# A change to a kernel

A Trainium2 kernel in Tile. Each change is traced through the code before it is run; then its result is given, and at the end why.

## The inputs

From the reference program:

~~~python
kernel_name = 'mk_conv_seq_d2_conv_nhwc64_677f05'
~~~

The reference program's inputs, by name, type and shape:

~~~text
x: float32 [4, 256, 256, 64]
L0_conv_g1: float32 [64]
L0_conv_b1: float32 [64]
L0_conv_g2: float32 [64]
L0_conv_b2: float32 [64]
L0_conv_w_te: float32 [64, 128]
L0_conv_b_te: float32 [128]
L0_conv_w_fc: float32 [256, 256]
L0_conv_b_fc: float32 [256]
L0_conv_w_tp: float32 [128, 64]
L0_conv_b_tp: float32 [64]
L0_conv_w_fe: float32 [64, 128]
L0_conv_b_fe: float32 [128]
L0_conv_w_dw: float32 [3, 3, 1, 128]
L0_conv_b_dw: float32 [128]
L0_conv_w_fp: float32 [128, 64]
L0_conv_b_fp: float32 [64]
L1_conv_w_real: float32 [64, 128, 128]
L1_conv_w_imag: float32 [64, 128, 128]
~~~

## The kernel

This version passes the check below. Parts that the changes do not touch are left out, as marked.

~~~python
from contextlib import ExitStack
from itertools import zip_longest
from types import SimpleNamespace
import numpy as np
import concourse.bass as bass
import concourse.tile as tile
from concourse import mybir
from concourse.masks import make_identity
from concourse._compat import with_exitstack
F32 = mybir.dt.float32
AF = mybir.ActivationFunctionType
ALU = mybir.AluOpType
AX = mybir.AxisListType
PSUM = bass.MemoryType.PSUM
DRAM = bass.MemoryType.DRAM
P = 128
N = 256
C = 64
HID = 128
KERNEL = 25
EPS = 1e-3
NPOS = float(N * N)
def _tables():
    n = np.arange(N)
    ang = 2.0 * np.pi * (np.outer(n, n) % N) / N
    cos, sin = np.cos(ang), np.sin(ang)
    fold = lambda m: m.reshape(2, P, -1).transpose(1, 0, 2).reshape(P, -1)
    kh = np.concatenate([np.arange(0, P, 2), np.arange(1, P, 2)])
    dh = np.concatenate([cos[:P, kh], -sin[:P, kh]], axis=1)
# ... lines 30 to 33 left out
    ihi[0] = 0.5 * cos[P, :P] / NPOS
    left = KERNEL - 1 - (KERNEL - 1) // 2
    avg = np.zeros((N, N))
    for t in range(N):
        for s in range(t - left, t - left + KERNEL):
            avg[t, min(max(s, 0), N - 1)] += 1.0 / KERNEL
    rest = np.eye(N) - avg
    fr, fi = cos[:P] @ rest, -sin[:P] @ rest
    icr, ici = 2.0 * cos[:P] / N, -2.0 * sin[:P] / N
    icr[0] *= 0.5
    taps = np.arange(9)
    dy, dx = taps // 3, taps % 3
    off_h = np.zeros((9, N))
    off_h[dy == 0, 0] = 1.0
    off_h[dy == 2, N - 1] = 1.0
    first = np.maximum(off_h, (dx == 0)[:, None])
    last = np.maximum(off_h, (dx == 2)[:, None])
    rows = off_h[:, [0, N - 1] * 4]
    edge = np.zeros((P, 2 * N + 8))
    edge[:9] = np.concatenate([first, last, rows], axis=1)
    by_parity = lambda m: np.concatenate([m[:P, 0::2], m[:P, 1::2]], axis=1)
    back = lambda m: np.concatenate([m[0::2, :P], m[1::2, :P]], axis=1)
    parts = {
        "dh": dh,
        "cw": by_parity(cos),
        "sw": by_parity(sin),
        "nsw": by_parity(-sin),
        "ci": back(cos),
        "si": back(sin),
        "nsi": back(-sin),
        "ihr": ihr,
        "ihi": ihi,
        "edge": edge,
        "f1": np.concatenate([fr, fi], axis=1),
        "f2": np.concatenate([-fi, fr], axis=1),
        "icr": icr,
        "ici": ici,
        "avgT": fold(avg.T),
    }
    cols, at = {}, 0
    for name, m in parts.items():
        cols[name] = (at, at + m.shape[1])
        at += m.shape[1]
    return np.concatenate(list(parts.values()), axis=1).astype(np.float32), cols
_TABLES, _COLS = _tables()
_L0_END = _COLS["ihi"][1]
_L1_START = _COLS["edge"][1]
@with_exitstack
def conv_seq_kernel(ctx: ExitStack, tc: tile.TileContext, a: dict, tables: bass.AP, out: bass.AP):
    nc = tc.nc
    x = a["x"]
    B = x.shape[0]
    consts = ctx.enter_context(tc.tile_pool(name="consts", bufs=1))
    psum = ctx.enter_context(tc.tile_pool(name="psum", bufs=8, space=PSUM))
    shared = ctx.enter_context(tc.tile_pool(name="shared", bufs=1))
    spill = ctx.enter_context(tc.tile_pool(name="spill", bufs=3, space=DRAM))
    spill1 = ctx.enter_context(tc.tile_pool(name="spill1", bufs=1, space=DRAM))
    def bank(name):
        return psum.tile([P, 512], F32, tag="bank", name=name)
    def column(ap):
        return ap.rearrange("(p o) -> p o", o=1)
    def row(ap):
        return ap.rearrange("(o n) -> o n", o=1)
    def const(shape, name):
        return consts.tile(shape, F32, tag=name, name=name)
    SW = 16
    x2_d = spill1.tile([B, N, N // SW, C, SW], F32, tag="x2_d", name="x2_d")
    tab = const([P, _L0_END], "tab")
    nc.sync.dma_start(tab, tables[:, :_L0_END])
    def table(name):
        return tab[:, _COLS[name][0] : _COLS[name][1]]
    halves = lambda name: table(name).rearrange("p (k n) -> p k n", k=2)
    dh, cw, sw, nsw = halves("dh"), halves("cw"), halves("sw"), halves("nsw")
    ci, si, nsi = halves("ci"), halves("si"), halves("nsi")
    ihr, ihi = table("ihr"), table("ihi")
    ident = const([P, P], "ident")
    make_identity(nc, ident)
# ... lines 111 to 126 left out
    with tc.tile_pool(name="prep", bufs=1) as prep:
        def load(shape, name, src):
            t = prep.tile(shape, F32, tag=name, name=name)
            nc.sync.dma_start(t, src)
            return t
# ... lines 132 to 141 left out
        centre = prep.tile([P, P], F32, tag="centre", name="centre")
# ... lines 143 to 146 left out
        w_teg = prep.tile([C, HID], F32, tag="w_teg", name="w_teg")
        nc.vector.tensor_scalar(w_teg, w_te, g1, None, ALU.mult)
        ps = bank("ps_teT")
        nc.tensor.matmul(ps[:, :C], w_teg, centre[:C, :C], start=True, stop=True)
        w_tegT = prep.tile([HID, C], F32, tag="w_tegT", name="w_tegT")
        nc.vector.tensor_copy(w_tegT, ps[:, :C])
        ps = bank("ps_wp")
# ... lines 154 to 158 left out
        ps = bank("ps_dc")
# ... lines 160 to 164 left out
        w_fe = prep.tile([P, HID], F32, tag="w_fe", name="w_fe")
        g2 = prep.tile([P, 1], F32, tag="g2", name="g2")
        for par in range(2):
# ... lines 168 to 178 left out
        w_feg = prep.tile([P, HID], F32, tag="w_feg", name="w_feg")
        nc.vector.tensor_scalar(w_feg, w_fe, g2, None, ALU.mult)
        ps = bank("ps_feg")
        nc.tensor.matmul(ps[:, :HID], centre, w_feg, start=True, stop=True)
        nc.vector.tensor_copy(w_feg, ps[:, :HID])
        w_dwh = prep.tile([P, 3, 4, HID], F32, tag="w_dwh", name="w_dwh")
# ... lines 185 to 187 left out
        w_mid = prep.tile([P, 3, HID], F32, tag="w_mid", name="w_mid")
        w_sum = prep.tile([P, 3, HID], F32, tag="w_sum", name="w_sum")
# ... lines 190 to 193 left out
        for dst, lo, dx in (
            (wc_main[0:C, 0], 0, 1),
            (wc_main[C:P, 0], C, 2),
            (wc_main[0:C, 1], 0, 0),
            (wc_main[C:P, 1], C, 1),
            (wc_half[0:C], 0, 2),
# ... lines 200 to 205 left out
        ps = bank("ps_b9")
# ... lines 207 to 209 left out
        b9 = prep.tile([9, HID], F32, tag="b9", name="b9")
        nc.vector.tensor_tensor(b9, b_fe9, ps[0:9, :HID], ALU.add)
        r_edge = prep.tile([9, HID], F32, tag="r_edge", name="r_edge")
        nc.vector.scalar_tensor_tensor(r_edge, b9, -1.0, w_dw, ALU.mult, ALU.mult)
        edge = load([9, 2 * N + 8], "edge", tables[0:9, _L0_END:_L1_START])
        ps = bank("ps_ec")
        nc.tensor.matmul(ps, r_edge, edge[:, 0 : 2 * N], start=True, stop=True)
        nc.vector.tensor_copy(edge_cols.rearrange("p e n -> p (e n)"), ps)
        ps = bank("ps_er")
        nc.tensor.matmul(ps[:, 0:8], r_edge, edge[:, 2 * N :], start=True, stop=True)
        nc.vector.tensor_copy(edge_rows.rearrange("p j e -> p (j e)"), ps[:, 0:8])
        ps = bank("ps_w9")
        nc.tensor.transpose(ps[:, 0:9], w_dw, ident[0:9, 0:9])
        sum9 = prep.tile([P, 1], F32, tag="sum9", name="sum9")
        nc.vector.tensor_reduce(sum9, ps[:, 0:9], AX.X, ALU.add)
        ps = bank("ps_bfe")
        nc.tensor.matmul(ps[:, 0:1], w_fe[0:C], b2, start=True, stop=True)
        bp = prep.tile([P, 1], F32, tag="bp", name="bp")
        nc.vector.tensor_scalar(bp, ps[:, 0:1], b_fe, sum9, ALU.add, ALU.mult)
        nc.vector.tensor_tensor(b_conv, bp, b_dw, ALU.add)
    def statistics(pool, src, name):
        n = src.shape[1]
        sq = shared.tile([P, n, C], F32, tag="sq", name=f"sq_{name}")
        total = pool.tile([P, n], F32, tag="total", name=f"total_{name}")
        var = pool.tile([P, n], F32, tag="var", name=f"var_{name}", bufs=3)
        squares = pool.tile([P, n], F32, tag="squares", name=f"squares_{name}")
        nc.scalar.activation(sq, src, AF.Square)
        nc.vector.tensor_reduce(total, src, AX.X, ALU.add)
        nc.vector.scalar_tensor_tensor(var, total, -1.0 / C, total, ALU.mult, ALU.mult)
        nc.vector.tensor_reduce(squares, sq, AX.X, ALU.add)
        nc.vector.scalar_tensor_tensor(var, var, C * EPS, squares, ALU.add, ALU.add)
        return var
    def scale(pool, src, dst, var, name):
        n = src.shape[1]
        rstd = pool.tile([P, n], F32, tag="rstd", name=f"rstd_{name}")
        nc.gpsimd.tensor_tensor(rstd, var, minus_half.to_broadcast([P, n]), ALU.pow)
        nc.gpsimd.tensor_tensor(dst, src, rstd.unsqueeze(2).to_broadcast([P, n, C]), ALU.mult)
    y_ds, u_ds = {}, {}
    def forward_h(pool):
        WH = 4
        NCH = P // WH
        flat = lambda t: t.rearrange("p t f w c -> p (t f w) c")
        chunks, var = {}, {}
        def load(j):
            b, q = divmod(j, NCH)
            xt = pool.tile([P, 2, 2, WH, C], F32, tag="xt", name=f"xt_{j}", bufs=3)
            for hf in range(2):
                w0 = hf * P + q * WH
                nc.sync.dma_start(
                    xt[:, :, hf],
                    x[b, :, w0 : w0 + WH, :].rearrange("(t p) w c -> p t w c", p=P),
                )
            chunks[j] = xt
        def measure(j):
            var[j] = statistics(pool, flat(chunks[j]), f"{j}")
        def norm(j):
            xt = flat(chunks[j])
            scale(pool, xt, xt, var.pop(j), f"{j}")
        def halves(j):
            xt = chunks[j]
            xb = pool.tile([P, 2, 2, WH, C], F32, tag="xb", name=f"xb_{j}", bufs=1)
            for i, op in enumerate((ALU.add, ALU.subtract)):
                nc.vector.tensor_tensor(xb[:, :, i], xt[:, :, 0], xt[:, :, 1], op)
            for i, op in enumerate((ALU.add, ALU.subtract)):
                nc.vector.tensor_tensor(xt[:, i], xb[:, 0], xb[:, 1], op)
        def transform(j):
            b, q = divmod(j, NCH)
            if q == 0:
                y_ds[b] = spill.tile([P, N, 2, C], F32, tag="y_d", name=f"y_d_{b}")
            xt = chunks.pop(j)
            yt = pool.tile([P, 2, WH, 2, C], F32, tag="yt", name=f"yt_{j}")
            for m in range(2):
                ps = bank(f"ps_y_{j}_{m}")
                for i in range(2):
                    nc.tensor.matmul(
                        ps[i * C : (i + 1) * C],
                        dh[:, m, i * C : (i + 1) * C],
                        xt[:, i].rearrange("p f w c -> p (f w c)"),
                        start=True,
                        stop=True,
                    )
                nc.scalar.copy(
                    yt[:, :, :, m, :], ps.rearrange("p (f w c) -> p f w c", f=2, c=C)
                )
            for par in range(2):
                w0 = par * P + q * WH
                nc.sync.dma_start(y_ds[b][:, w0 : w0 + WH], yt[:, par])
        return SimpleNamespace(
            load=load, measure=measure, norm=norm, halves=halves, transform=transform
        )
    def spectral(pool):
        KG, ZS = 4, 1
        NG = P // KG
        groups, per_group = {}, {}
        def load_group(j):
            b, g = divmod(j, NG)
            yb = pool.tile([P, 2, KG, 2 * C], F32, tag="yb", name=f"yb_{j}")
            for t in range(2):
                nc.sync.dma_start(
                    yb[:, t],
                    y_ds[b][g * KG : (g + 1) * KG, t * P : (t + 1) * P].rearrange(
                        "k p r c -> p k (r c)"
                    ),
                )
            groups[j] = yb
        def begin(j):
            yb = groups[j]
            blocks = [(yb, k) for k in range(KG)]
            if j % NG == 0:
                yr = pool.tile([P, 2, 2, 2 * C], F32, tag="yr", name=f"yr_{j}", bufs=1)
                nc.vector.memset(yr[:, :, :, C:], 0.0)
                nc.vector.tensor_copy(
                    yr[:, :, :, 0:C],
                    yb[:, :, 0, :].rearrange("p t (j c) -> p t j c", j=2),
                )
                blocks = [(yr, 0), (yr, 1)] + blocks[1:]
            zt = pool.tile([P, 2, 2, KG, C], F32, tag="zt", name=f"zt_{j}")
            groups[j] = zt
            per_group[j] = [blocks[i : i + 2] for i in range(0, len(blocks), 2)]
        prs = []
        for j in range(B * NG):
            slot = 0
            count = KG // 2 + (j % NG == 0)
            for i in range(count):
                prs.append({"g": j, "i": i, "n": f"{j}_{i}", "special": j % NG == 0 and i == 0})
                prs[-1]["last"] = i == count - 1
                prs[-1]["slot"] = slot
                slot += 1 if prs[-1]["special"] else 2
        def transform_full(pr):
            if pr["i"] == 0 and pr["g"] + 1 < B * NG:
                load_group(pr["g"] + 1)
            pr["blocks"] = per_group[pr["g"]][pr["i"]]
            ps = bank(f"ps_x_{pr['n']}")
            pr["todo"] = [
                (ps[:, j * N + t * P : j * N + (t + 1) * P], blk[:, t, k, :], t)
                for j, (blk, k) in enumerate(pr["blocks"])
                for t in range(2)
            ]
            pr["ps"] = ps
            for i, (dst, y, t) in enumerate(pr["todo"]):
                nc.tensor.matmul(dst, y, cw[:, t, :], start=i == 0, stop=False)
        def transform_half(pr):
            todo = pr.pop("todo")
            for i, (dst, y, t) in enumerate(todo):
                last = i == len(todo) - 1
                nc.tensor.matmul(dst[0:C], y[:, C:], sw[:, t, :], start=False, stop=last)
                nc.tensor.matmul(dst[C:], y[:, 0:C], nsw[:, t, :], start=False, stop=last)
            xs = pool.tile([P, 2, N], F32, tag="xs", name=f"xs_{pr['n']}")
            nf = len(pr["blocks"]) * N
            nc.scalar.copy(xs.rearrange("p j n -> p (j n)")[:, :nf], pr.pop("ps")[:, :nf])
            pr["xs"] = xs
            if pr["last"] and pr["g"] + 1 < B * NG:
                begin(pr["g"] + 1)
        def mix(pr):
            nf = len(pr["blocks"]) * N
            rhs = pr["xs"].rearrange("p j n -> p (j n)")[:, :nf]
            gts, res = [], []
            for half in range(2):
                cols = slice(half * HID, (half + 1) * HID)
                n = f"{pr['n']}_{half}"
                pss = [bank(f"ps_p_{n}_{r}") for r in range(2)]
                for r, ps in enumerate(pss):
                    rows = slice(r * C, (r + 1) * C)
                    nc.tensor.matmul(
                        ps[:, :nf],
                        wp[rows, cols],
                        rhs[rows],
                        start=True,
                        stop=r == 1 or not pr["special"],
                    )
                if pr["special"]:
                    nc.tensor.matmul(
                        pss[0][:, 0:1], w_fc[:, 0, cols], v_dc, start=False, stop=True
                    )
                gt = pool.tile([P, 2, 512], F32, tag=f"g{half}", name=f"g_{n}")
                nc.scalar.copy(gt[:, 1, :nf], pss[1][:, :nf])
                gts.append(gt)
                res.append(pss[0][:, :nf])
            pr["gts"], pr["nf"], pr["re"] = gts, nf, res
        def both(pr):
            nf = pr["nf"]
            for gt, re in zip(pr["gts"], pr.pop("re")):
                for i, op in enumerate((ALU.add, ALU.subtract)):
                    nc.vector.tensor_tensor(gt[:, i, :nf], re, gt[:, 1, :nf], op)
        def activate(pr):
            for half, gt in enumerate(pr["gts"]):
                g = gt[:, :, : pr["nf"]]
                nc.scalar.activation(g, g, AF.Gelu, bias=b_fc[:, half : half + 1])
        def fold(pr):
            for half, gt in enumerate(pr["gts"]):
                g = gt[:, :, : pr["nf"]]
                eng, op = ((nc.vector, ALU.add), (nc.gpsimd, ALU.subtract))[half]
                eng.tensor_tensor(g[:, 0], g[:, 0], g[:, 1], op)
            pr["d"] = [gt[:, 0] for gt in pr["gts"]]
        def project(pr):
            dr, di = pr["d"]
            ps = bank(f"ps_z_{pr['n']}")
            if pr["special"]:
                nf = N
                first = slice(0, N), slice(N, 2 * N)
                parts = (
                    ((w_tp, dr[:, first[0]]), (nw_tp, di[:, first[1]])),
                    ((w_tp, di[:, first[0]]), (w_tp, dr[:, first[1]])),
                )
                for r, terms in enumerate(parts):
                    for i, (w, d) in enumerate(terms):
                        nc.tensor.matmul(
                            ps[r * C : (r + 1) * C, :nf], w, d, start=i == 0, stop=i == 1 and r == 1
                        )
                    if r == 0:
                        nc.tensor.matmul(ps[0:C, 0:1], b_tp, at_dc, start=False, stop=True)
            else:
                nf = pr["nf"]
                for r, d in enumerate((dr, di)):
                    nc.tensor.matmul(
                        ps[r * C : (r + 1) * C, :nf], w_tp, d[:, :nf], start=True, stop=True
                    )
            zs = pool.tile([P, 512], F32, tag="zs", name=f"zs_{pr['n']}", bufs=ZS)
            nc.scalar.copy(zs[:, :nf], ps[:, :nf])
            pr["zs"] = zs[:, :nf]
        def turn(pr):
            zt, zs = groups[pr["g"]], pr["zs"]
            nf = zs.shape[1]
            ps = bank(f"ps_zt_{pr['n']}")
            for i in range(nf // P):
                nc.tensor.transpose(ps[:, i * P : (i + 1) * P], zs[:, i * P : (i + 1) * P], ident)
            nb = nf // N
            nc.scalar.copy(
                zt.rearrange("p t r k c -> p k (t r) c")[:, pr["slot"] : pr["slot"] + nb],
                ps[:, :nf].rearrange("p (j q c) -> p j q c", j=nb, c=C),
            )
        def back_w(pr):
            if not pr["last"]:
                return
            b, g = divmod(pr["g"], NG)
            if g == 0:
                u_ds[b] = spill.tile([P, N, 2, C], F32, tag="u_d", name=f"u_d_{b}")
            zt = groups.pop(pr["g"])
            ut = pool.tile([P, 2, KG, 2, C], F32, tag="ut", name=f"ut_{pr['g']}")
            pss = []
            for t in range(2):
                ps = bank(f"ps_u_{pr['g']}_{t}")
                for r, tbs in enumerate(((ci, nsi), (si, ci))):
                    for ri, tb in enumerate(tbs):
                        nc.tensor.matmul(
                            ps[:, r * KG * C : (r + 1) * KG * C],
                            tb[:, t, :],
                            zt[:, t, ri].rearrange("p k c -> p (k c)"),
                            start=ri == 0,
                            stop=ri == 1,
                        )
                pss.append(ps)
            even, odd = (ps.rearrange("p (r k c) -> p r k c", r=2, c=C) for ps in pss)
            u0, u1 = (ut[:, wt].rearrange("p k r c -> p r k c") for wt in range(2))
            nc.scalar.copy(u0, even)
            nc.vector.tensor_tensor(u1, u0, odd, ALU.subtract)
            nc.vector.tensor_tensor(u0, u0, odd, ALU.add)
            for wt in range(2):
                nc.sync.dma_start(
                    u_ds[b][g * KG : (g + 1) * KG, wt * P : (wt + 1) * P].rearrange(
                        "k p r c -> p k (r c)"
                    ),
                    ut[:, wt].rearrange("p k r c -> p k (r c)"),
                )
        def of(f):
            return lambda i: f(prs[i]) if 0 <= i < len(prs) else None
        return SimpleNamespace(
            load=load_group,
            begin=begin,
            xc=of(transform_full),
            xh=of(transform_half),
            mix=of(mix),
            both=of(both),
            activate=of(activate),
            fold=of(fold),
            project=of(project),
            turn=of(turn),
            back_w=of(back_w),
        )
    def convolution(pool):
        W = 8
        NCH = N // W
        TD, XN, FS = 4, 1, 2
        NP = W // 2
        x1s, ucs, var, xns, ts, ends, stores, gs, left = {}, {}, {}, {}, {}, {}, {}, {}, {}
        rows = lambda t: t.rearrange("p t w c -> p (t w) c")
        name = lambda j: f"c_{j[0]}_{j[1]}"
        def load_u(j):
            b, q = j
            ucs[j] = pool.tile([P, W, 2, C], F32, tag="uc", name=f"uc_{name(j)}")
            nc.sync.dma_start(ucs[j], u_ds[b][:, q * W : (q + 1) * W])
        def load_x(j):
            b, q = j
            x1s[j] = pool.tile([P, 2, W, C], F32, tag="x1", name=f"x1_{name(j)}", bufs=6)
            nc.sync.dma_start(
                x1s[j], x[b, :, q * W : (q + 1) * W, :].rearrange("(t p) w c -> p t w c", p=P)
            )
        def back_h(j):
            uc = ucs.pop(j)
            pss = [bank(f"ps_s_{name(j)}_{i}") for i in range(2)]
            for r, tb in enumerate((ihr, ihi)):
                for i in range(2):
                    nc.tensor.matmul(
                        pss[i],
                        tb[i * C : (i + 1) * C],
                        uc[i * C : (i + 1) * C, :, r, :],
                        start=r == 0,
                        stop=r == 1,
                    )
            left["s", j] = [ps.rearrange("p (w c) -> p w c", c=C) for ps in pss]
        def residual(j):
            x1, (se, so) = x1s[j], left.pop(("s", j))
            nc.vector.tensor_tensor(
                x1, x1, se.unsqueeze(1).to_broadcast([P, 2, W, C]), ALU.add
            )
            for t, op in enumerate((ALU.add, ALU.subtract)):
                nc.vector.tensor_tensor(x1[:, t], x1[:, t], so, op)
        def measure(j):
            var[j] = statistics(pool, rows(x1s[j]), name(j))
        def norm(j):
            xns[j] = pool.tile([P, 2, W, C], F32, tag="xn", name=f"xn_{name(j)}", bufs=XN)
            scale(pool, rows(x1s[j]), rows(xns[j]), var.pop(j), name(j))
        tt = pool.tile([P, NP, N + 2], F32, tag="tt", name="tt", bufs=1)
        nc.vector.memset(tt[:, :, 0 : N + 2 : N + 1], 0.0)
        def to_channels(jj):
            xn = xns.pop(jj)
            for j in range(0, NP, 2):
                ps = bank(f"ps_t_{name(jj)}_{j}")
                for i in range(2):
                    for t in range(2):
                        nc.tensor.transpose(
                            ps[:, i * N + t * P : i * N + (t + 1) * P],
                            xn[:, t, 2 * (j + i) : 2 * (j + i) + 2, :].rearrange(
                                "p w c -> p (w c)"
                            ),
                            ident,
                        )
                nc.scalar.copy(
                    tt[:, j : j + 2, 1 : N + 1], ps.rearrange("p (j h) -> p j h", j=2)
                )
        def row_sums(j):
            td = pool.tile([P, 4, NP, P], F32, tag="td", name=f"td_{name(j)}", bufs=TD)
            by_row = lambda lo: tt[:, :, lo : lo + N].rearrange("p j (i r) -> p r j i", r=2)
            for r, k in ((0, 0), (1, 3)):
                nc.vector.tensor_tensor(
                    td[:, k], by_row(0)[:, r], by_row(2)[:, r], ALU.subtract
                )
            even, odd = by_row(1)[:, 0], by_row(1)[:, 1]
            nc.vector.tensor_tensor(td[:, 1], odd, even, ALU.add)
            nc.vector.tensor_tensor(td[:, 2], odd, even, ALU.subtract)
            ts[j] = td
        def beside(j, par):
            b, q = j
            got = ((0, q - 1, NP - 1, 1), (1, q, 0, NP - 1)) if par == 0 else (
                (0, q, 1, NP - 1), (NP - 1, q + 1, 0, 1)
            )
            return [(s, ts[b, k], at, n) for s, k, at, n in got if 0 <= k < NCH]
# ... lines 567 to 595 left out
        def conv_first(j):
            gs[j] = [
                pool.tile([P, NP, N], F32, tag=f"h{par}", name=f"h_{name(j)}_{par}")
                for par in range(2)
            ]
            odd = [g[:, :, 1:N:2] for g in gs[j]]
            m1s, left["m", j] = products(j, (1, 2))
            for par, m1 in enumerate(m1s):
                nc.scalar.copy(odd[par], m1)
        def combine_first(j):
            even, odd = ([g[:, :, r:N:2] for g in gs[j]] for r in range(2))
            for par, m2 in enumerate(left.pop(("m", j))):
                nc.vector.tensor_tensor(even[par], odd[par], m2, ALU.add)
                nc.vector.tensor_tensor(odd[par], odd[par], m2, ALU.subtract)
        def conv_rest(j):
            left["r", j] = products(j, (0, 3))
        def combine_rest(j):
            for r, ms in enumerate(left.pop(("r", j))):
                for par, m in enumerate(ms):
                    g = gs[j][par][:, :, r:N:2]
                    nc.vector.tensor_tensor(g, g, m, (ALU.add, ALU.subtract)[r])
            for par, g in enumerate(gs[j]):
                lo, hi = 0, NP
                if j[1] == 0 and par == 0:
                    nc.vector.tensor_tensor(g[:, 0], g[:, 0], edge_cols[:, 0], ALU.add)
                    lo = 1
                if j[1] == NCH - 1 and par == 1:
                    hi = NP - 1
                    nc.vector.tensor_tensor(g[:, hi], g[:, hi], edge_cols[:, 1], ALU.add)
                both = g[:, lo:hi, 0 : N : N - 1]
                nc.vector.tensor_tensor(both, both, edge_rows[:, lo:hi], ALU.add)
        def activate(j):
            for g in gs[j]:
                flat = g.rearrange("p j h -> p (j h)")
                nc.scalar.activation(flat, flat, AF.Gelu, bias=b_conv)
        def finish(j, i0):
            ps = bank(f"ps_f_{name(j)}_{i0}")
            for par in range(2):
                nc.tensor.matmul(
                    ps[par * C : (par + 1) * C],
                    w_fp,
                    gs[j][par][:, i0 : i0 + 2, :].rearrange("p j h -> p (j h)"),
                    start=True,
                    stop=True,
                )
            fs = pool.tile([P, 2, 2, P], F32, tag="fs", name=f"fs_{name(j)}_{i0}", bufs=FS)
            nc.scalar.copy(fs.rearrange("p i t h -> p (i t h)"), ps)
            ends[j, i0] = fs
        def turn(j):
            left["f", j] = []
            for i0 in range(0, NP, 2):
                fs = ends.pop((j, i0))
                ps = bank(f"ps_ft_{name(j)}_{i0}")
                pv = ps.rearrange("p (t w c) -> p t w c", t=2, c=C)
                for t in range(2):
                    for i in range(2):
                        nc.tensor.transpose(
                            pv[:, t, 2 * i : 2 * i + 2, :].rearrange("p w c -> p (w c)"),
                            fs[:, i, t],
                            ident,
                        )
                left["f", j].append((i0, pv))
        def store(j):
            b, q = j
            x1 = x1s.pop(j)
            for i0, pv in left.pop(("f", j)):
                s, w0 = divmod(q * W + 2 * i0, SW)
                if s not in stores:
                    stores[s] = pool.tile([P, 2, C, SW], F32, tag="st", name=f"st_{b}_{s}")
                for t in range(2):
                    nc.vector.tensor_tensor(
                        stores[s][:, t, :, w0 : w0 + 4].rearrange("p c w -> p w c"),
                        x1[:, t, 2 * i0 : 2 * i0 + 4, :],
                        pv[:, t],
                        ALU.add,
                    )
                if w0 + 4 == SW:
                    st = stores.pop(s)
                    for t in range(2):
                        nc.sync.dma_start(x2_d[b, t * P : (t + 1) * P, s], st[:, t])
            del gs[j]
        def of(f):
            return lambda j, *args: f(j, *args) if j is not None else None
        return SimpleNamespace(
            load_u=of(load_u),
            load_x=of(load_x),
            back_h=of(back_h),
            residual=of(residual),
            measure=of(measure),
            norm=of(norm),
            to_channels=of(to_channels),
            row_sums=of(row_sums),
            first=of(conv_first),
            combine_first=of(combine_first),
            rest=of(conv_rest),
            combine_rest=of(combine_rest),
            activate=of(activate),
            finish=of(finish),
            turn=of(turn),
            store=of(store),
        )
    m_d = spill1.tile([C, P, 2, N], F32, tag="m_d", name="m_d")
    def matrices(pool):
        t1 = pool.tile([P, tables.shape[1] - _L1_START], F32, tag="t1", name="t1", bufs=1)
        nc.sync.dma_start(t1, tables[:, _L1_START:])
        def table1(name):
            return t1[:, _COLS[name][0] - _L1_START : _COLS[name][1] - _L1_START]
        f1, f2, icr, ici = (table1(k) for k in ("f1", "f2", "icr", "ici"))
        avgT = table1("avgT")
        CG = 4
        w = {}
        def load(c):
            for k, name in enumerate(("w_real", "w_imag")):
                w[k] = pool.tile([P, CG, P], F32, tag=f"w{k}", name=f"w{k}_{c}", bufs=3)
                nc.sync.dma_start(w[k], a[name][c : c + CG].rearrange("c m k -> m c k"))
        def first(c):
            ps = bank(f"ps_v_{c}")
            nc.tensor.matmul(ps, w[0][:, c % CG, :], f1, start=True, stop=False)
            nc.tensor.matmul(ps, w[1][:, c % CG, :], f2, start=False, stop=True)
            vs = pool.tile([P, 2, N], F32, tag="vs", name=f"vs_{c}", bufs=4)
            nc.scalar.copy(vs.rearrange("p r n -> p (r n)"), ps)
            return c, vs
        def second(c, vs):
# ... lines 719 to 728 left out
            mt = pool.tile([P, 2, N], F32, tag="mt", name=f"mt_{c}", bufs=3)
# ... lines 730 to 740 left out
    CG = 8
    CM, CO = 2, 2
    BH = max(1, B // 2)
    b_fp = const([P, C], "b_fp")
    nc.sync.dma_start(b_fp, row(a["b_fp"]).to_broadcast([P, C]))
    def x2_load(pool, c, b0, bufs):
        xc = pool.tile([P, 2, BH, N // SW, CG, SW], F32, tag="xc", name=f"xc_{c}_{b0}", bufs=bufs)
        for b in range(BH):
            for t in range(2):
                nc.sync.dma_start(
                    xc[:, t, b], x2_d[b0 + b, t * P : (t + 1) * P, :, c : c + CG, :]
                )
        return xc
    def matrix_load(pool, c):
        mt = pool.tile([P, CM, 2, N], F32, tag="mt", name=f"mt_{c}", bufs=6)
        nc.sync.dma_start(mt, m_d[c : c + CM].rearrange("c p t n -> p c t n"))
        return mt
    def layer1(c, b0, mts, xc, pool):
        nf = BH * N
        oc = None
        for i in range(CG):
            if i % CO == 0:
                oc = pool.tile([P, 2, BH, CO, N], F32, tag="oc", name=f"oc_{c + i}_{b0}", bufs=2)
            for to in range(2):
                ps = bank(f"ps_o_{c + i}_{to}_{b0}")
                for t in range(2):
# ... lines 767 to 772 left out
                    )
                dst = oc[:, to, :, i % CO, :]
                src = ps[:, :nf].rearrange("p (b n) -> p b n", n=N)
                bias = b_fp[:, c + i : c + i + 1]
                if to:
                    nc.scalar.activation(dst, src, AF.Identity, bias=bias)
                else:
                    nc.vector.tensor_scalar(dst, src, bias, None, ALU.add)
            if i % CO == CO - 1:
                at = c + i + 1 - CO
                for to in range(2):
                    for b in range(BH):
                        nc.sync.dma_start(
                            out[b0 + b, to * P : (to + 1) * P, at : at + CO, :], oc[:, to, b]
                        )
    ET = mybir.EngineType
    in_order = tc.manual_schedule(engines={ET.PE, ET.DVE, ET.Activation, ET.Pool})
    FWD, KH, COLS = P // 4, P // 2 + 1, N // 8
    S0 = FWD + 3
    def opened(b):
        return divmod(KH * (b + 1) + 3, 2)
    chunk_at, at = {}, 0
    for b in range(B):
        at = max(at, S0 + opened(b)[0] + 1)
        for q in range(COLS):
            chunk_at[at] = (b, q)
            at += 1
    END = at + 4
    def starting(n, f, m):
        if n >= 2:
            f.transform(n - 2)
        f.load(n + 1)
        f.measure(n)
        next(m, None)
        f.norm(n)
        if n >= 1:
            f.halves(n - 1)
        next(m, None)
    class Absent:
        def __getattr__(self, name):
            return lambda *args: None
    absent = Absent()
    def period(n, f, s, c):
        i = 2 * (n - S0)
        j = [chunk_at.get(n - k) for k in range(5)]
        ahead = chunk_at.get(n + 1)
        f0, f1, f2, fn = (f if n - k < B * FWD else absent for k in (0, 1, 2, -1))
        c.back_h(j[0])
        c.combine_first(j[3])
        s.both(i - 2)
        c.residual(j[0])
        s.mix(i - 1)
        s.activate(i - 2)
        c.finish(j[4], 0)
        c.finish(j[4], 2)
        if ahead and ahead[1]:
            c.load_u(ahead)
        s.both(i - 1)
        s.fold(i - 2)
        c.measure(j[0])
        s.activate(i - 1)
        s.xc(i)
        s.back_w(i - 4)
        s.turn(i - 3)
        c.to_channels(j[1])
        c.norm(j[0])
        c.row_sums(j[1])
        c.rest(j[3])
        f0.measure(n)
        s.xh(i)
        f2.transform(n - 2)
        fn.load(n + 1)
        s.project(i - 2)
        c.combine_rest(j[3])
        s.fold(i - 1)
        f0.norm(n)
        c.turn(j[4])
        c.store(j[4])
        if ahead and ahead[1]:
            c.load_x(ahead)
        f1.halves(n - 1)
        c.activate(j[3])
        s.xc(i + 1)
        s.back_w(i - 3)
        s.turn(i - 2)
        c.first(j[2])
        s.mix(i)
        s.xh(i + 1)
        s.project(i - 1)
        if ahead and not ahead[1]:
            c.load_u(ahead)
            c.load_x(ahead)
    with in_order, ExitStack() as right:
        with (
            tc.tile_pool(name="fwd", bufs=2, side="left") as fwd,
            tc.tile_pool(name="mix", bufs=2, side="left") as mixing,
        ):
            f, s = forward_h(fwd), spectral(mixing)
            f.load(0)
            with tc.tile_pool(name="matrices", bufs=2, side="right") as pool:
                m = matrices(pool)
                for n in range(S0):
                    starting(n, f, m)
                s.load(0)
                s.begin(0)
            conv = right.enter_context(tc.tile_pool(name="conv", bufs=2, side="right"))
# ... lines 879 to 881 left out
        with tc.tile_pool(name="seq", bufs=1, side="left", reuse_waits="tile") as seq:
# ... lines 883 to 887 left out
            with tc.tile_pool(name="seq2", bufs=1, side="right", reuse_waits="tile") as seq2:
# ... lines 889 to 895 left out
_INS = {
# ... lines 897 to 907 left out
def kernel(**inputs):
# ... lines 909 to 913 left out
    for name, short in _INS.items():
        v = np.ascontiguousarray(inputs[name])
        arrays[f"in_{name}_dram"] = v
        aps[short] = nc.dram_tensor(
# ... lines 918 to 920 left out
    tables = nc.dram_tensor("in_tables_dram", _TABLES.shape, F32, kind="ExternalInput").ap()
    b = inputs["x"].shape[0]
    out = nc.dram_tensor("out_0_dram", (b, N, C, N), F32, kind="ExternalOutput").ap()
# ... lines 924 to 928 left out
~~~

## The check

Each version is built for the chip and then run in the instruction-level simulator with its race detector on. The run must end, and the outputs must be finite and agree with the reference within bounds. A version can fail by a data race, a semaphore race, a deadlock, NaN or inf, wrong values, a read of memory that it has not written, or a refusal by the build. The simulator fills memory that was never written with NaN and refuses most reads of bytes that still belong to an earlier tile. Tile gives a tile its slot at its first write; tiles of one tag take their slots in the order in which the code first writes them, while other ready work may be reordered; a deadlock over slots is found when the kernel is built.

## Change 1, to the kernel above

~~~diff
--- before.py
+++ after.py
@@ -51,13 +51,23 @@
     rows = off_h[:, [0, N - 1] * 4]
     edge = np.zeros((P, 2 * N + 8))
     edge[:9] = np.concatenate([first, last, rows], axis=1)
-    by_parity = lambda m: np.concatenate([m[:P, 0::2], m[:P, 1::2]], axis=1)
+    quarter = np.arange(P // 2)
+    xre = np.zeros((P, 2, P))
+    plain = np.ones((P, 2))
+    for par in range(2):
+        xre[: P // 2, par] = cos[quarter, par::2]
+        xre[P // 2 :, par] = sin[quarter, par::2]
+        xre[P // 2, par] = (cos, sin)[par][P // 2, par::2]
+        plain[P // 2 + 1 - par :, par] = 0.0
+    xim = xre * np.where(plain == 1.0, 1.0, -1.0)[:, :, None]
+    xre, xim = xre.reshape(P, -1), xim.reshape(P, -1)
     back = lambda m: np.concatenate([m[0::2, :P], m[1::2, :P]], axis=1)
     parts = {
         "dh": dh,
-        "cw": by_parity(cos),
-        "sw": by_parity(sin),
-        "nsw": by_parity(-sin),
+        "xre": xre,
+        "xim": xim,
+        "plain": plain,
+        "turned": 1.0 - plain,
         "ci": back(cos),
         "si": back(sin),
         "nsi": back(-sin),
@@ -103,7 +113,8 @@
     def table(name):
         return tab[:, _COLS[name][0] : _COLS[name][1]]
     halves = lambda name: table(name).rearrange("p (k n) -> p k n", k=2)
-    dh, cw, sw, nsw = halves("dh"), halves("cw"), halves("sw"), halves("nsw")
+    dh, xre, xim = halves("dh"), halves("xre"), halves("xim")
+    plain, turned = table("plain"), table("turned")
     ci, si, nsi = halves("ci"), halves("si"), halves("nsi")
     ihr, ihi = table("ihr"), table("ihi")
     ident = const([P, P], "ident")
@@ -239,63 +250,104 @@
         nc.vector.tensor_reduce(squares, sq, AX.X, ALU.add)
         nc.vector.scalar_tensor_tensor(var, var, C * EPS, squares, ALU.add, ALU.add)
         return var
-    def scale(pool, src, dst, var, name):
-        n = src.shape[1]
+    def root(pool, var, name):
+        n = var.shape[1]
         rstd = pool.tile([P, n], F32, tag="rstd", name=f"rstd_{name}")
         nc.gpsimd.tensor_tensor(rstd, var, minus_half.to_broadcast([P, n]), ALU.pow)
+        return rstd
+    def scale(src, dst, rstd):
+        n = src.shape[1]
         nc.gpsimd.tensor_tensor(dst, src, rstd.unsqueeze(2).to_broadcast([P, n, C]), ALU.mult)
     y_ds, u_ds = {}, {}
     def forward_h(pool):
-        WH = 4
-        NCH = P // WH
+        WH = 2
+        NCH = P // 2 // WH
         flat = lambda t: t.rearrange("p t f w c -> p (t f w) c")
-        chunks, var = {}, {}
+        chunks, var, rstd, sums = {}, {}, {}, {}
         def load(j):
             b, q = divmod(j, NCH)
-            xt = pool.tile([P, 2, 2, WH, C], F32, tag="xt", name=f"xt_{j}", bufs=3)
-            for hf in range(2):
-                w0 = hf * P + q * WH
-                nc.sync.dma_start(
-                    xt[:, :, hf],
-                    x[b, :, w0 : w0 + WH, :].rearrange("(t p) w c -> p t w c", p=P),
-                )
+            w0 = q * WH
+            xt = pool.tile([P, 2, 4, WH, C], F32, tag="xt", name=f"xt_{j}", bufs=3)
+            cols = lambda at, n: x[b, :, at : at + n, :].rearrange("(t p) w c -> p t w c", p=P)
+            for f in range(2):
+                nc.sync.dma_start(xt[:, :, 2 * f], cols(f * P + w0, WH))
+                if q == 0:
+                    nc.sync.dma_start(xt[:, :, 2 * f + 1, 0:1], cols(f * P + P - 1, 1))
+                    nc.sync.dma_start(xt[:, :, 2 * f + 1, 1:2], cols(f * P + P // 2, 1))
+                else:
+                    nc.sync.dma_start(xt[:, :, 2 * f + 1], cols(f * P + P - w0 - 1, WH))
             chunks[j] = xt
         def measure(j):
             var[j] = statistics(pool, flat(chunks[j]), f"{j}")
         def norm(j):
+            rstd[j] = root(pool, var.pop(j), f"{j}")
+        def scaled(j):
             xt = flat(chunks[j])
-            scale(pool, xt, xt, var.pop(j), f"{j}")
+            scale(xt, xt, rstd.pop(j))
         def halves(j):
-            xt = chunks[j]
-            xb = pool.tile([P, 2, 2, WH, C], F32, tag="xb", name=f"xb_{j}", bufs=1)
+            xt = chunks.pop(j)
+            xb = pool.tile([P, 2, 2, 2, WH, C], F32, tag="xb", name=f"xb_{j}", bufs=1)
+            for par, op in enumerate((ALU.add, ALU.subtract)):
+                nc.vector.tensor_tensor(
+                    xb[:, :, par].rearrange("p t f w c -> p t (f w c)"),
+                    xt[:, :, 0:2].rearrange("p t f w c -> p t (f w c)"),
+                    xt[:, :, 2:4].rearrange("p t f w c -> p t (f w c)"),
+                    op,
+                )
+            one, two = xb[:, :, :, 0], xb[:, :, :, 1, ::-1]
+            new = [xt[:, :, 0:4:3], xt[:, :, 1:3]]
+            if j % NCH == 0:
+                nc.vector.tensor_copy(xt[:, :, 0:4:2, 0], one[:, :, :, 0])
+                nc.vector.tensor_copy(xt[:, :, 1:4:2, 0], two[:, :, :, 0])
+                one, two = one[:, :, :, 1], two[:, :, :, 1]
+                new = [v[:, :, :, 1] for v in new]
+            for dst, op in zip(new, (ALU.add, ALU.subtract)):
+                nc.vector.tensor_tensor(dst, one, two, op)
+            sums[j] = xb.rearrange("p t r f w c -> p t (r f w c)")
             for i, op in enumerate((ALU.add, ALU.subtract)):
-                nc.vector.tensor_tensor(xb[:, :, i], xt[:, :, 0], xt[:, :, 1], op)
-            for i, op in enumerate((ALU.add, ALU.subtract)):
-                nc.vector.tensor_tensor(xt[:, i], xb[:, 0], xb[:, 1], op)
+                x0, x1 = (xt[:, t].rearrange("p f w c -> p (f w c)") for t in range(2))
+                nc.vector.tensor_tensor(sums[j][:, i], x0, x1, op)
         def transform(j):
             b, q = divmod(j, NCH)
             if q == 0:
                 y_ds[b] = spill.tile([P, N, 2, C], F32, tag="y_d", name=f"y_d_{b}")
-            xt = chunks.pop(j)
-            yt = pool.tile([P, 2, WH, 2, C], F32, tag="yt", name=f"yt_{j}")
+            xb = sums.pop(j)
+            yt = pool.tile([P, 2, 2, WH, 2, C], F32, tag="yt", name=f"yt_{j}")
+            pss = []
             for m in range(2):
                 ps = bank(f"ps_y_{j}_{m}")
                 for i in range(2):
                     nc.tensor.matmul(
                         ps[i * C : (i + 1) * C],
                         dh[:, m, i * C : (i + 1) * C],
-                        xt[:, i].rearrange("p f w c -> p (f w c)"),
+                        xb[:, i],
                         start=True,
                         stop=True,
                     )
+                pss.append(ps.rearrange("p (r f w c) -> p r f w c", r=2, f=2, c=C))
+            for m in range(2):
+                dst = yt[:, :, :, :, m, :]
+                ap = list(dst.ap)
+                ap[1] = (ap[1][0] + (1 - 2 * m) * C, ap[1][1])
                 nc.scalar.copy(
-                    yt[:, :, :, m, :], ps.rearrange("p (f w c) -> p f w c", f=2, c=C)
-                )
+                    bass.AP(dst.tensor, dst.offset, ap), pss[m].rearrange("p r f w c -> p f r w c")
+                )
+            if q == 0:
+                for m in range(2):
+                    nc.scalar.copy(yt[:, 1, 0, 0, m, :], pss[m][:, 0, 1, 0])
             for par in range(2):
-                w0 = par * P + q * WH
-                nc.sync.dma_start(y_ds[b][:, w0 : w0 + WH], yt[:, par])
+                rows = y_ds[b][:, par * P : (par + 1) * P].rearrange("k (f r) m c -> k f r m c", f=2)
+                nc.sync.dma_start(
+                    rows[:, :, q * WH : (q + 1) * WH].rearrange("k f r m c -> k f (r m c)"),
+                    yt[:, :, par].rearrange("p f w m c -> p f (w m c)"),
+                )
         return SimpleNamespace(
-            load=load, measure=measure, norm=norm, halves=halves, transform=transform
+            load=load,
+            measure=measure,
+            norm=norm,
+            scaled=scaled,
+            halves=halves,
+            transform=transform,
         )
     def spectral(pool):
         KG, ZS = 4, 1
@@ -317,11 +369,15 @@
             blocks = [(yb, k) for k in range(KG)]
             if j % NG == 0:
                 yr = pool.tile([P, 2, 2, 2 * C], F32, tag="yr", name=f"yr_{j}", bufs=1)
-                nc.vector.memset(yr[:, :, :, C:], 0.0)
-                nc.vector.tensor_copy(
-                    yr[:, :, :, 0:C],
-                    yb[:, :, 0, :].rearrange("p t (j c) -> p t j c", j=2),
-                )
+                for r in range(2):
+                    for part, mask in enumerate((plain, turned)):
+                        at = ((r + part) % 2) * C
+                        nc.vector.tensor_tensor(
+                            yr[:, :, r, part * C : (part + 1) * C],
+                            yb[:, :, 0, at : at + C],
+                            mask.unsqueeze(2).to_broadcast([P, 2, C]),
+                            ALU.mult,
+                        )
                 blocks = [(yr, 0), (yr, 1)] + blocks[1:]
             zt = pool.tile([P, 2, 2, KG, C], F32, tag="zt", name=f"zt_{j}")
             groups[j] = zt
@@ -335,33 +391,29 @@
                 prs[-1]["last"] = i == count - 1
                 prs[-1]["slot"] = slot
                 slot += 1 if prs[-1]["special"] else 2
-        def transform_full(pr):
+        def transform_w(pr):
             if pr["i"] == 0 and pr["g"] + 1 < B * NG:
                 load_group(pr["g"] + 1)
-            pr["blocks"] = per_group[pr["g"]][pr["i"]]
+            blocks = per_group[pr["g"]][pr["i"]]
             ps = bank(f"ps_x_{pr['n']}")
-            pr["todo"] = [
-                (ps[:, j * N + t * P : j * N + (t + 1) * P], blk[:, t, k, :], t)
-                for j, (blk, k) in enumerate(pr["blocks"])
-                for t in range(2)
-            ]
-            pr["ps"] = ps
-            for i, (dst, y, t) in enumerate(pr["todo"]):
-                nc.tensor.matmul(dst, y, cw[:, t, :], start=i == 0, stop=False)
-        def transform_half(pr):
-            todo = pr.pop("todo")
-            for i, (dst, y, t) in enumerate(todo):
-                last = i == len(todo) - 1
-                nc.tensor.matmul(dst[0:C], y[:, C:], sw[:, t, :], start=False, stop=last)
-                nc.tensor.matmul(dst[C:], y[:, 0:C], nsw[:, t, :], start=False, stop=last)
+            for j, (blk, k) in enumerate(blocks):
+                for t in range(2):
+                    for r, tb in enumerate((xre, xim)):
+                        nc.tensor.matmul(
+                            ps[r * C : (r + 1) * C, j * N + t * P : j * N + (t + 1) * P],
+                            blk[:, t, k, r * C : (r + 1) * C],
+                            tb[:, t, :],
+                            start=True,
+                            stop=True,
+                        )
             xs = pool.tile([P, 2, N], F32, tag="xs", name=f"xs_{pr['n']}")
-            nf = len(pr["blocks"]) * N
-            nc.scalar.copy(xs.rearrange("p j n -> p (j n)")[:, :nf], pr.pop("ps")[:, :nf])
+            nf = pr["nf"] = len(blocks) * N
+            nc.scalar.copy(xs.rearrange("p j n -> p (j n)")[:, :nf], ps[:, :nf])
             pr["xs"] = xs
             if pr["last"] and pr["g"] + 1 < B * NG:
                 begin(pr["g"] + 1)
         def mix(pr):
-            nf = len(pr["blocks"]) * N
+            nf = pr["nf"]
             rhs = pr["xs"].rearrange("p j n -> p (j n)")[:, :nf]
             gts, res = [], []
             for half in range(2):
@@ -385,7 +437,7 @@
                 nc.scalar.copy(gt[:, 1, :nf], pss[1][:, :nf])
                 gts.append(gt)
                 res.append(pss[0][:, :nf])
-            pr["gts"], pr["nf"], pr["re"] = gts, nf, res
+            pr["gts"], pr["re"] = gts, res
         def both(pr):
             nf = pr["nf"]
             for gt, re in zip(pr["gts"], pr.pop("re")):
@@ -398,8 +450,8 @@
         def fold(pr):
             for half, gt in enumerate(pr["gts"]):
                 g = gt[:, :, : pr["nf"]]
-                eng, op = ((nc.vector, ALU.add), (nc.gpsimd, ALU.subtract))[half]
-                eng.tensor_tensor(g[:, 0], g[:, 0], g[:, 1], op)
+                op = (ALU.add, ALU.subtract)[half]
+                nc.gpsimd.tensor_tensor(g[:, 0], g[:, 0], g[:, 1], op)
             pr["d"] = [gt[:, 0] for gt in pr["gts"]]
         def project(pr):
             dr, di = pr["d"]
@@ -476,8 +528,8 @@
         return SimpleNamespace(
             load=load_group,
             begin=begin,
-            xc=of(transform_full),
-            xh=of(transform_half),
+            x=of(transform_w),
+            done=of(lambda pr: pr["last"]),
             mix=of(mix),
             both=of(both),
             activate=of(activate),
@@ -491,7 +543,7 @@
         NCH = N // W
         TD, XN, FS = 4, 1, 2
         NP = W // 2
-        x1s, ucs, var, xns, ts, ends, stores, gs, left = {}, {}, {}, {}, {}, {}, {}, {}, {}
+        x1s, ucs, var, xns, ts, ends, stores, gs, left, rstd = ({} for _ in range(10))
         rows = lambda t: t.rearrange("p t w c -> p (t w) c")
         name = lambda j: f"c_{j[0]}_{j[1]}"
         def load_u(j):
@@ -527,8 +579,10 @@
         def measure(j):
             var[j] = statistics(pool, rows(x1s[j]), name(j))
         def norm(j):
+            rstd[j] = root(pool, var.pop(j), name(j))
+        def scaled(j):
             xns[j] = pool.tile([P, 2, W, C], F32, tag="xn", name=f"xn_{name(j)}", bufs=XN)
-            scale(pool, rows(x1s[j]), rows(xns[j]), var.pop(j), name(j))
+            scale(rows(x1s[j]), rows(xns[j]), rstd.pop(j))
         tt = pool.tile([P, NP, N + 2], F32, tag="tt", name="tt", bufs=1)
         nc.vector.memset(tt[:, :, 0 : N + 2 : N + 1], 0.0)
         def to_channels(jj):
@@ -683,6 +737,7 @@
             residual=of(residual),
             measure=of(measure),
             norm=of(norm),
+            scaled=of(scaled),
             to_channels=of(to_channels),
             row_sums=of(row_sums),
             first=of(conv_first),
@@ -790,7 +845,7 @@
     FWD, KH, COLS = P // 4, P // 2 + 1, N // 8
     S0 = FWD + 3
     def opened(b):
-        return divmod(KH * (b + 1) + 3, 2)
+        return divmod(KH * (b + 1) + 1, 2)
     chunk_at, at = {}, 0
     for b in range(B):
         at = max(at, S0 + opened(b)[0] + 1)
@@ -803,8 +858,9 @@
             f.transform(n - 2)
         f.load(n + 1)
         f.measure(n)
+        f.norm(n)
         next(m, None)
-        f.norm(n)
+        f.scaled(n)
         if n >= 1:
             f.halves(n - 1)
         next(m, None)
@@ -817,48 +873,54 @@
         j = [chunk_at.get(n - k) for k in range(5)]
         ahead = chunk_at.get(n + 1)
         f0, f1, f2, fn = (f if n - k < B * FWD else absent for k in (0, 1, 2, -1))
+        early = s.done(i - 3)
         c.back_h(j[0])
         c.combine_first(j[3])
-        s.both(i - 2)
+        s.both(i - 1)
         c.residual(j[0])
-        s.mix(i - 1)
-        s.activate(i - 2)
+        s.activate(i - 1)
+        s.fold(i - 1)
+        s.project(i - 2)
         c.finish(j[4], 0)
         c.finish(j[4], 2)
+        s.x(i)
         if ahead and ahead[1]:
             c.load_u(ahead)
-        s.both(i - 1)
-        s.fold(i - 2)
         c.measure(j[0])
-        s.activate(i - 1)
-        s.xc(i)
-        s.back_w(i - 4)
-        s.turn(i - 3)
+        c.norm(j[0])
         c.to_channels(j[1])
-        c.norm(j[0])
         c.row_sums(j[1])
+        s.turn(i - 2)
+        s.back_w(i - 3)
+        c.scaled(j[0])
         c.rest(j[3])
-        f0.measure(n)
-        s.xh(i)
+        if early:
+            f0.measure(n)
+            f0.norm(n)
+            f0.scaled(n)
+        s.mix(i)
+        c.combine_rest(j[3])
+        s.both(i)
+        s.project(i - 1)
+        s.x(i + 1)
         f2.transform(n - 2)
         fn.load(n + 1)
-        s.project(i - 2)
-        c.combine_rest(j[3])
-        s.fold(i - 1)
-        f0.norm(n)
+        c.activate(j[3])
+        f1.halves(n - 1)
         c.turn(j[4])
         c.store(j[4])
         if ahead and ahead[1]:
             c.load_x(ahead)
-        f1.halves(n - 1)
-        c.activate(j[3])
-        s.xc(i + 1)
-        s.back_w(i - 3)
-        s.turn(i - 2)
+        s.turn(i - 1)
+        s.back_w(i - 2)
+        s.activate(i)
+        s.fold(i)
+        if not early:
+            f0.measure(n)
+            f0.norm(n)
+            f0.scaled(n)
         c.first(j[2])
-        s.mix(i)
-        s.xh(i + 1)
-        s.project(i - 1)
+        s.mix(i + 1)
         if ahead and not ahead[1]:
             c.load_u(ahead)
             c.load_x(ahead)
~~~

### Trace

1. The hunks, in order.
   - `_tables`: `cw`/`sw`/`nsw` give way to `xre`, `xim` (256 columns each) and `plain`, `turned` (2 each). The views of `tab` follow.
   - `scale` is split into `root` (tag `rstd`) and `scale`.
   - `forward_h`: `WH = 2`, mirrored columns in `xt`, sums in `xb` (bufs=1), `yt` with a hand-built AP, new rows in `y_d`.
   - `begin`: masked products fill `yr`.
   - `transform_w` replaces the full/half pair, with tags `bank` and `xs`.
   - `fold` is all on Pool. `done` is added, and `norm`/`scaled` are split in the convolution.
   - `opened`: `+3` becomes `+1`. `starting` and `period` are reordered (tags `g0`, `g1`, `zs`, `zt`, `xn`, DRAM `y_d`, `u_d`).

2. Do the loads cover each column once? At q=5, w0=10: slot 0 holds columns 10,11 and slot 1 holds 117,118, while slots 2 and 3 hold the same plus 128. `::-1` pairs 10 with 118 and 11 with 117. At q=31, 62,63 pair with 66,65. At q=0, slot 1 holds 127 then 64, so reversed they are 64,127: column 1 pairs with 127, and 0 and 64 are copied alone. All 128 columns of a half are covered.

3. Are the signs right? For even frequencies the mirror is the conjugate, so cosine needs the sum. For odd ones it is the negated conjugate, so cosine needs the difference. `xt[:, :, 0:4:3]` receives the sums: index 0 is (even, cosine), index 3 is (odd, sine). `xt[:, :, 1:3]` receives the differences: index 1 is (even, sine), index 2 is (odd, cosine). With index = 2r+f, r is parity and f is cosine/sine, as `p (r f w c)` reads them.

4. Does the hand-built AP stay inside `yt`? The strides after the partition are 512, 256, 128, 64, 1. For m=0 the f step is 576, so f=1 lands in m slot 1. For m=1 it is 448, so f=1 lands in slot 0. The largest offset for m=0 is 576+256+128+63=1023, inside 1024. The partition step is unchanged. Sine rows therefore hold (imaginary, real), which fits `xre` and the sign-flipped `xim`. Row 64 of the even half must stay unturned. The q=0 copy to `yt[:, 1, 0, 0, m, :]` rewrites it, and `plain[P // 2 + 1 - par :, par] = 0.0` keeps row 64 plain only for par 0. `xre[P // 2, par]` supplies cos or sin of 64.

5. Operand patterns: `dst` in `halves` merges to steps 512, 384, 1; `two` merges t and parity to 256, then -64, then 1. Both fit three free dimensions once merged. The ACT copy has four free dimensions unmerged. The Trainium skill names a 4-D layout for engine operands and 3-D patterns for `tensor_tensor`. Whether the builder merges `dst` is not printed, so a small risk remains.

6. `begin`: for r=0, part 0 takes plain times slot 0 and part 1 takes turned times slot 1, both real-row data. For r=1 the slots are swapped. All 256 columns of each `yr` block are written. In `transform_w` each matmul is a complete group with `start=True, stop=True` on its own columns. The skill's PSUM page says that the flag clears bits and not data, so finished neighbours survive.

7. Slots. `xt` stays 1024 floats, `xb` 1024, `yt` 1024. With `xb` bufs=1, `transform(n-2)` precedes `halves(n-1)` in both schedules, so the slot is read before its next write. `g0`/`g1`: `project(i-2)` precedes `mix(i)`, and `project(i-1)` precedes `mix(i+1)`, so two slots suffice. `zs` goes project, turn, project, turn. `xn` is consumed by `to_channels(j[1])` before `scaled(j[0])`. Fold on Pool touches SBUF only.

8. Is `y_d` full before a new batch is loaded? Chunk 63 is transformed at n=65. Group 32 is loaded by `x(63)`, the first pair of group 31, in the period with i=62, n=66. That is later, so it closes.

9. Is `u_d` full before `load_u`? The number of batches must be at least 2, since `starting` runs to n=34 and loads chunk 35, which is batch 1. Each batch has 3+31*2=65 pairs: batch 0 ends with pair 64, batch 1 with pair 129.
   - Batch 0: `back_w(i-2)` with i=66 handles pair 64, n=35+33=68. `opened(0)` = divmod(66,2) gives 33, so the first chunk is at 69. `load_u` for q=0 stands at the end of period 68, after `back_w`. This closes.
   - Batch 0 uses 69 to 100. For batch 1, `opened(1)` = divmod(131,2) gives 65, so `at = max(101, 101)` = 101. The load of (1, 0) is issued at the end of n=100, where i=130.
   - In n=100 the calls are `back_w(127)` and `back_w(128)`. Pair 128 is the first of group 63, so `if not pr["last"]: return` ends it. Pair 129 is odd, so only `s.back_w(i - 3)` reaches it, with i=132, n=101.

10. Does the old constant agree with this count? Formerly `back_w(i-4)` and `back_w(i-3)` with `+3`: pair 64 at i=68, period 34, and `opened` 34; pair 129 at i=132, period 66, and 133//2=66. Both fit. Now the even last pair moved one period earlier while the odd one stayed in period 66, yet `opened(1)` fell from 66 to 65. The disagreement is real.

11. What does the early load read? `nc.sync.dma_start(ucs[j], u_ds[b][:, q * W : (q + 1) * W])` takes all 128 k rows. Group 63 is g=31 of batch 1, rows 124 to 127, written only in n=101. `u_ds[1]` exists already, and those rows were never written. In n=101 the load of (1, 1) also stands before `s.back_w(i - 3)`. Tile traces dependencies in code order: the load has no earlier writer for these rows, and the later store is ordered after the load. No race follows, and no wait supplies the data. `back_h` at n=101 would carry the NaN fill into its sums.

12. Deciding places partly left out: `_tables`, `kernel`, `layer1`, `matrices`, `products`, `second`, and the loop over `period`. None of the printed calls can store group 63 before n=101. The algebra and slots close. The fault met first, on every schedule, is the DMA that reads rows 124 to 127 of `u_d_1` before any write. NaN downstream is the same fault seen later. The unmerged 4-D operand is only a possible build refusal. The forecast is a read of never-written memory.

Verdict before the run: it reads memory that it has not written, or goes out of bounds (chance of passing: 6 in 100).

### Result

The version produced NaN or inf.

~~~text
NonfiniteError: u_d_1_7242 has 4096 nan elements, 3.125%
~~~

## Trying a fix

Steps 9 and 11 found it: the four unwritten rows of `u_d_1`, over 8 columns, 2 parts and 64 channels, are the 4096 elements, 4/128 or 3.125%. `opened` must round up so that odd last pairs count; `+ 2` does that and keeps batch 0's earlier start.

~~~diff
--- before.py
+++ after.py
@@ -846,5 +846,5 @@
     S0 = FWD + 3
     def opened(b):
-        return divmod(KH * (b + 1) + 1, 2)
+        return divmod(KH * (b + 1) + 2, 2)
     chunk_at, at = {}, 0
     for b in range(B):
~~~

Batch 0 keeps `opened` 33 and its first chunk at 69. Batch 1 gets 132//2=66 and starts at 102, so its first load stands at the end of n=101, after `back_w(129)`. Period 101 has no new chunk, which `of` and `ahead` accept. The remainder also changes, but printed lines use only `[0]`. Wrong values later in the run, hidden by the NaN, remain the main risk. Chance of passing: 88 in 100.

The patched version passed the check.

The run passes: the NaN in `u_d_1` is gone, and the wrong values that the try named as its main risk did not appear. The patched version was not run on a chip. The patch cures the fault, since the store of group 63 now stands before the load in code order. It gives up batch 1's start at n=101, leaving no new chunk in that period, and keeps batch 0's start at 69.

## Why change 1 failed

The deciding rule is that of step 11: Tile makes a read wait only for writers that stand before it in code order, so `opened` and the order of the calls in `period` together have to place each load after the stores of the rows that it reads. The old `+ 3`, paired with `s.back_w(i - 4)` and `s.back_w(i - 3)`, did so for the two batches counted in step 10.

The fault would meet a chip too (not run): the load would fetch whatever DRAM held, and `back_h` would sum it.

The trace in hindsight. Step 9 decided the case by counting the periods, and step 10 confirmed it against the old constant. Step 12 rightly put the fault at the load itself, ahead of any NaN downstream. The verdict named the class as a read of unwritten memory; the run reports that same read as NaN, by the fill that it met in `u_d_1`.

The runs settle the doubt of step 5: the build accepted `dst` in `halves` and the copy with the hand-built AP, and the patched version keeps both. They also bear out the sign algebra of steps 2 to 4, since the patched version leaves those lines alone and its outputs agree with the reference. Of the left-out lines that step 12 names, the count of periods rests on one, the loop over `period`: it is taken to call `period` once for each n in rising order, and the 4096 elements agree with that.

To carry over. When a hand-written schedule moves a producer's last step or its consumer's start constant, compute both periods for every batch, odd and even last index alike, and check that the store is issued before the load.
